# A change to a kernel

A Trainium2 kernel in raw Bass. Each change is traced through the code before it is run; then its result is given, and at the end why.

## The inputs

From the reference program:

~~~python
kernel_name = 'mk_early_fusion_d1_tok_img256_r4_c5a8d3'
~~~

The reference program's inputs, by name, type and shape:

~~~text
x: float32 [4, 64, 128, 64]
txt: float32 [4, 128, 64]
L0_tok_W: float32 [64, 1152]
L0_attn_W_in: float32 [128, 64]
L0_attn_conv_w: float32 [64, 1, 4]
L0_attn_conv_b: float32 [64]
L0_attn_W_bc: float32 [128, 64]
L0_attn_b_bc: float32 [128]
L0_attn_W_lam: float32 [64, 64]
L0_attn_b_lam: float32 [64]
L0_attn_A: float32 [64, 64]
L0_attn_W_out: float32 [64, 64]
L0_ffn_Wq_pk: float32 [64, 512]
L0_ffn_pk_keys: float32 [2, 64, 8, 32]
L0_ffn_Wq: float32 [64, 512]
L0_ffn_keys_table: float32 [32768, 64]
L0_ffn_values_table: float32 [32768, 64]
L0_ffn_Wo: float32 [512, 64]
~~~

## The kernel

This version passes the check below. Parts that the changes do not touch are left out, as marked.

~~~python
from contextlib import ExitStack
import numpy as np
import concourse.bass as bass
from concourse import mybir
F32 = mybir.dt.float32
BF16 = mybir.dt.bfloat16
U32 = mybir.dt.uint32
ALU = mybir.AluOpType
ACT = mybir.ActivationFunctionType
AX = mybir.AxisListType
P = 128
BATCH, CHANNELS, TIME, VARS = 4, 64, 128, 64
PATCH, STRIDE = 16, 8
PATCHES = TIME // STRIDE
FREQS = PATCH // 2 + 1
DIM = 64
TEXT = 128
TOKENS = VARS * PATCHES
LEN = TOKENS + TEXT
TILES = LEN // P
STATE = 64
TAPS = 4
PAIRS = STATE // 2
CHUNKS = 3
CH = LEN // CHUNKS
UNITS = CHUNKS * PAIRS
LAG = 4
HEAD_TICKS = PAIRS + LAG
SCAN_TICKS = UNITS + 2 * LAG
HEADS = 8
KEYS = 64
TOP = 16
FOLDED = TOP // 2
KEYDIM = 32
ROW = 2 * DIM
LIMITS = [TOP // (a + 1) for a in range(TOP)]
PLACES = [sum(LIMITS[:a]) for a in range(TOP)]
CANDS = sum(LIMITS)
LOWEST = float(np.finfo(np.float32).min)
MASKED = -1e30
LN_EPS = 1e-5
DECAY_EPS = 1e-6
NORMS = [("in", 0), ("out", 0), ("in", 1), ("in", 2), ("out", 1), ("out", 2)]
PARTS = 3
PICKS = 4
CREDIT = 2
RANK_STEPS = 25
TICKS = ((5, 5, 5, 4), (6, 6, 5, 0), (4, 4, 4, 4), (4, 4, 4, 4), (0, 0, 0, 0),
         (0, 4, 4, 4), (4, 4, 4, 3), (3, 3, 3, 0), (0, 0, 0, 0))
FOLLOWING = {
    (0, 1): [("front", 2, 0)], (0, 2): [("front", 2, 1)], (0, 3): [("front", 2, 2)], (1, 0): [("front", 2, 3)],
    (1, 2): [("out", 1, 0)], (1, 3): [("out", 1, 1), ("out", 1, 2)],
    (3, 3): [("out", 2, 0)], (4, 0): [("out", 2, 1), ("out", 2, 2)],
    (4, 1): [("tok", 0, 0)], (4, 2): [("tok", 1, 0)], (4, 3): [("front", 0, 0), ("front", 0, 1)],
    (5, 0): [("front", 0, 2), ("front", 0, 3)],
    (7, 2): [("out", 0, 0)], (7, 3): [("out", 0, 1), ("out", 0, 2)],
    (8, 0): [("front", 1, 0)], (8, 1): [("front", 1, 1)], (8, 2): [("front", 1, 2)], (8, 3): [("front", 1, 3)],
}
OWN = (("front", 2), ("out", 1), ("out", 2))
def attended(t, s):
    if s:
        return t, s - 1
    return (t - 1, HEADS // 2 - 1) if t else None
def stages(kind):
    if kind == "first":
        for half in range(2):
            yield "tok", half, 0
        for part in range(4):
            yield "front", 0, part
        yield "keys", 0, 0
        yield "ticks", 0, range(HEAD_TICKS)
        for part in range(3):
            yield "out", 0, part
        yield "sim", 0, 0
        for s in range(4):
            yield "rank", 0, s
        yield "sim", 1, 0
        for part in range(4):
            yield "front", 1, part
        yield "step", 0, (0, range(HEAD_TICKS, HEAD_TICKS + TICKS[0][0]))
        yield "query", 0, 0
        return
    ahead = kind == "turn"
    tick = HEAD_TICKS + TICKS[0][0]
    for t in range(TILES):
        for s in range(t == 0, HEADS // 2):
            n = TICKS[t][s] if ahead or tick < SCAN_TICKS else 0
            yield "step", t, (s, range(tick, tick + n))
            tick += n
            if s == 0:
                yield "finish", t - 1, 0
                yield "query", t, 0
            for stage in FOLLOWING.get((t, s), ()):
                if ahead or stage[:2] in OWN:
                    yield stage
        if ahead or t + 2 < TILES:
            yield "sim", t + 2, 0
    if ahead:
        yield "step", TILES, (0, range(tick, tick + TICKS[0][0]))
    else:
        yield "step", TILES - 1, (HEADS // 2, range(0))
    yield "finish", TILES - 1, 0
    if ahead:
        yield "query", TILES, 0
    yield "close", TILES - 1, 0
# ... lines 106 to 135 left out
    def __init__(self, sem, lists):
        self.sem = sem
        self.at = {kind: {key: i for i, key in enumerate(steps)} for kind, steps in lists.items()}
        self.first, self.turn = len(lists["first"]), len(lists["turn"])
    def before(self, kind, b, key):
        i = self.at[kind][key]
        return i if kind == "first" else b * self.turn + (self.first + i)
    def after(self, kind, b, key):
        i = self.at[kind][key] + 1 if key else 0
        return i if kind == "first" else b * self.turn + (self.first + i)
def program(nc, x, text, text_t, w_tok, dft, w_in, conv_w, conv_b, w_bc, b_bc, w_lam, b_lam, decay, w_out,
            w_qpk, keys, w_q, tables, w_o, ident_d, fold_d, causal_d, out):
    kinds = ("first", "turn", "last")
    with ExitStack() as ctx:
        def sb(name, shape, dt=F32):
            return ctx.enter_context(nc.sbuf_tensor(name, shape, dt))
        def ps(name, shape):
            return ctx.enter_context(nc.psum_tensor(name, shape, F32))
        def sem(name):
            return ctx.enter_context(nc.semaphore(name))
        wide = ps("wide", [P, 3, 512])
        small = ps("small", [P, 512])
        attn = ps("attn", [P, 512])
        bwide = ps("bwide", [P, 512])
        cwide = ps("cwide", [P, 512])
        ysum = ps("ysum", [P, 512])
        wide_flat = wide[:].rearrange("p a b -> p (a b)")
        ident = sb("ident", [P, P])
        fold = sb("fold", [P, DIM])
        causal = sb("causal", [P, P])
        dft_s = sb("dft_s", [2 * FREQS, PATCH])
        mean_w = sb("mean_w", [DIM, DIM])
        one_eps = sb("one_eps", [P, 1])
        ln_eps = sb("ln_eps", [P, 1])
        w_eff = sb("w_eff", [P, STRIDE, DIM])
        win = sb("win", [DIM, 3, DIM])
        cw = sb("cw", [P, TAPS])
        cb = sb("cb", [P, 1])
        wbc = sb("wbc", [DIM, P])
        bbc = sb("bbc", [P, 1])
        wlam = sb("wlam", [DIM, 2, DIM])
        blam = sb("blam", [P, 1])
        nblam = sb("nblam", [P, 1])
        wout = sb("wout", [P, DIM])[DIM:P, :]
        coef = sb("coef", [P, PAIRS])
        coef2 = sb("coef2", [P, PAIRS])
        wcomb = sb("wcomb", [DIM, 2 * HEADS * KEYS])
        wq = sb("wq", [DIM, HEADS * DIM])
        wo = sb("wo", [P, HEADS * DIM // P, DIM])
        head_base = sb("head_base", [P, HEADS], U32)
        place = sb("place", [P, CANDS], U32)
        h_both = sb("h_both", [P, LEN])
        h_t, h1_t = h_both[0:DIM, :], h_both[DIM:P, :]
        upad = sb("upad", [P, LEN + TAPS - 1])
        x_c = upad[0:DIM, TAPS - 1:]
        bc_f = sb("bc_f", [P, CH])
        bc_t = sb("bc_t", [P, PARTS, LEN], BF16)
        u_t = sb("u_t", [P, LEN])
        sig = sb("sig", [P, LEN])
        xn_gate = sb("xn_gate", [P, LEN])
        xn_t, gate = xn_gate[0:DIM, :], xn_gate[DIM:P, :]
        carry = sb("carry", [P, PAIRS])
        gy = sb("gy", [P, CH])[DIM:P, :]
        arena = sb("arena", [P, 12 * CH])
        x2 = arena[:, 0:64 * VARS].rearrange("p (t v) -> p t v", v=VARS)
        def ring(first, n):
            return [arena[:, (first + i) * CH:(first + i + 1) * CH] for i in range(n)]
        lam_r, v_r, z_r, hs_r, cy_r = ring(0, 3), ring(3, 3), ring(6, 2), ring(8, 2), ring(10, 2)
        xc, sq, rr = (sb(name, [DIM, CH])[:] for name in ("xc", "sq", "rr"))
        pick = [sb(f"pick{i}", [P, 2, DIM], BF16) for i in range(PICKS)]
        sims = sb("sims", [P, 2 * HEADS, KEYS])
        top_v = sb("top_v", [P, 2 * HEADS, TOP])
        top_i = sb("top_i", [P, 2 * HEADS, TOP], U32)
        idx1 = sb("idx1", [P, HEADS, TOP])
        cand = sb("cand", [P, HEADS, CANDS])
        cand_i = sb("cand_i", [P, HEADS, CANDS])
        best = sb("best", [P, HEADS, TOP])
        best_at = sb("best_at", [P, HEADS, TOP], U32)
        hot = sb("hot", [P, 2, TOP, CANDS])
# ... lines 215 to 220 left out
        rows = sb("rows", [P, HEADS, TOP, ROW])
# ... lines 222 to 239 left out
        def x_place(kind, half):
            return x2_late if kind == "first" and half else x2
# ... lines 242 to 250 left out
        wide_filled = Count(sem("wide_filled"), {k: wide_steps(k) for k in kinds})
        wide_drained = Count(sem("wide_drained"), {k: wide_steps(k) for k in kinds})
        small_filled = Count(sem("small_filled"), {k: small_steps(k, True) for k in kinds})
        small_drained = Count(sem("small_drained"), {k: small_steps(k, False) for k in kinds})
        squared = sem("squared")
        log_ready = sem("log_ready")
        inv_ready = sem("inv_ready")
        newton = sem("newton")
        normed = sem("normed")
        convolved = sem("convolved")
        u_copied = sem("u_copied")
        sig_exp = sem("sig_exp")
        bc_rounded = sem("bc_rounded")
        bc_rest = sem("bc_rest")
        sig_step = sem("sig_step")
        lam_ready = sem("lam_ready")
        lam2_ready = sem("lam2_ready")
        z_log = sem("z_log")
        picked = sem("picked")
        z_ready = sem("z_ready")
        b_ready = sem("b_ready")
        c_ready = sem("c_ready")
        bu_ready = sem("bu_ready")
        scaled = sem("scaled")
        scanned = sem("scanned")
        carried = sem("carried")
        cy_ready = sem("cy_ready")
        y_summed = sem("y_summed")
        gated = sem("gated")
        h1_copied = sem("h1_copied")
        rank_step = sem("rank_step")
# ... lines 282 to 306 left out
        ]
        def ring_free(eng, s, value):
            if not isinstance(value, int) or value > 0:
                eng.wait_ge(s, value)
        def plain(eng):
            eng.sem_inc(passed, 1)
        def norm_of(i, where, c):
            return len(NORMS) * i + NORMS.index((where, c))
        def cols_of(c):
            return slice(c * CH, (c + 1) * CH)
        def tick_batch(b, v):
            return (b, v) if v < SCAN_TICKS else (b + 1, v - SCAN_TICKS)
        def unit_at(v, behind):
            head = v < HEAD_TICKS
            u = v - behind - (0 if head else LAG)
            return u if (0 if head else PAIRS) <= u < (PAIRS if head else UNITS) else None
        block = ctx.enter_context(nc.Block())
        @block.sync
        def _(sync):
            for dst, src in ((dft_s[:], dft), (w18, w_tok)):
                sync.dma_start(dst, src).then_inc(fourier_in, 16)
            for dst, src in loads:
                sync.dma_start(dst, src).then_inc(weights_in, 16)
            def load_half(kind, b, i, half):
                lo = 64 * half
                place = x_place(kind, half)
                if half and kind != "first":
                    sync.wait_ge(wide_filled.sem, wide_filled.after(kind, b, ("tok", 0)))
                elif not half:
                    ring_free(sync, y_summed, UNITS * i)
                sync.dma_start(place[0:CHANNELS, :, :], x[i, :, lo:lo + 64, :]).then_inc(x_in[half], 16)
                if half == 0:
                    sync.dma_start(place[CHANNELS:P, :, :],
                                   x[i, :, STRIDE:STRIDE + 64, :]).then_inc(x_in[0], 16)
                    ring_free(sync, h1_copied, CHUNKS * i)
                    sync.dma_start(h_t[:, TOKENS:LEN], text_t[i]).then_inc(text_in, 16)
                else:
                    last = 64 - STRIDE
                    sync.dma_start(place[CHANNELS:P, 0:last, :],
                                   x[i, :, lo + STRIDE:TIME, :]).then_inc(x_in[1], 16)
                    sync.dma_start(place[CHANNELS:P, last:64, :],
                                   x[i, :, TIME - 1:TIME, :].broadcast_to([CHANNELS, STRIDE, VARS])
                                   ).then_inc(x_in[1], 16)
            def store(b, t):
                sync.wait_ge(out_ready, TILES * b + t + 1 + CREDIT)
                sync.dma_start(out[b, t * P:(t + 1) * P, :], out_s[:]).then_inc(stored, 16)
            sync.sem_inc(stored, 16 * CREDIT)
            for half in range(2):
                load_half("first", 0, 0, half)
            for b in range(BATCH - 1):
                for t in range(TILES):
                    if t in (3, 4):
                        load_half("turn", b, b + 1, t - 3)
                    store(b, t)
            for t in range(TILES):
                store(BATCH - 1, t)
            sync.wait_ge(stored, 16 * (TILES * BATCH + CREDIT))
        @block.gpsimd
        def _(pool):
            nc.gpsimd.iota(head_base[:], [[KEYS * KEYS, HEADS]], base=0,
                           channel_multiplier=0).then_inc(pos_ready, 1)
            nc.gpsimd.iota(place[:], [[1, CANDS]], base=0, channel_multiplier=0).then_inc(pos_ready, 1)
            pool.wait_ge(wide_filled.sem, wide_filled.after("first", 0, "wcomb"))
            pool.wait_ge(set_up, SETUP_STEPS)
            def gather(b):
                for t in range(TILES):
                    g = TILES * b + t
                    for h in range(HEADS):
                        pool.wait_ge(row_i_ready, HEADS // 2 * g + h // 2 + 1)
                        pool.wait_ge(rows_summed[h], g + CREDIT)
                        plain(pool)
                        for j in range(TOP):
                            at = h * TOP + j
                            nc.gpsimd.indirect_dma_start(
                                rows[:, h, j, :], None, tables,
                                bass.IndirectOffsetOnAxis(ap=row_i[:, t % 3, at:at + 1], axis=0),
                            ).then_inc(gathered[h], 16)
            for b in range(BATCH - 1):
                gather(b)
            gather(BATCH - 1)
        @block.scalar
        def _(act):
            nc.scalar.preload_act_table_set(EXP_AND_LN)
            act.wait_ge(weights_in, 16 * len(loads))
            act.wait_ge(set_up, 2)
            nc.scalar.activation(sp[1], sp[0], ACT.Exp).then_inc(spread, 1)
            act.wait_ge(wide_filled.sem, wide_filled.after("first", 0, "weff"))
            nc.scalar.copy(w_eff[:].rearrange("p k o -> p (k o)"), wide_flat[:, 0:512]).then_inc(wide_drained.sem, 1)
            act.wait_ge(set_up, SETUP_STEPS)
            def keys_copy():
                act.wait_ge(wide_filled.sem, wide_filled.after("first", 0, "wcomb"))
                nc.scalar.copy(wcomb[:], wide_flat[0:DIM, 0:1024]).then_inc(wide_drained.sem, 1)
            def full(kind, b, key):
                act.wait_ge(wide_filled.sem, wide_filled.after(kind, b, key))
            def inverse_root(kind, b, i, where, c):
                n = norm_of(i, where, c)
                full(kind, b, (where, c, "var"))
                nc.scalar.activation(sq, wide[0:DIM, 0, 0:CH], ACT.Ln, bias=ln_eps[0:DIM, :]).then_inc(log_ready, 1)
                act.wait_ge(log_ready, n + 1)
                nc.scalar.activation(sq, sq, ACT.Exp, scale=-0.5).then_inc(inv_ready, 1)
            def tok(kind, b, i, half):
                full(kind, b, ("tok", half))
                if half == 0:
                    ring_free(act, h1_copied, CHUNKS * i)
                dst = h_t[:, 0:TOKENS].rearrange("o (v n) -> o n v", n=PATCHES)[:, 8 * half:8 * half + 8, :]
                src = wide[0:DIM, 0, :].rearrange("o (n v) -> o n v", v=VARS)
                nc.scalar.copy(dst, src).then_inc(wide_drained.sem, 1)
            def front(kind, b, i, c, part):
                if part == 1:
                    inverse_root(kind, b, i, "in", c)
                elif part == 2:
                    full(kind, b, ("in", c, "proj"))
                    nc.scalar.copy(upad[:, TAPS - 1:][:, cols_of(c)], wide[:, 1, 0:CH]).then_inc(u_copied, 1)
                    nc.scalar.activation(gate[:, cols_of(c)], wide[DIM:P, 0, 0:CH], ACT.Gelu
                                         ).then_inc(wide_drained.sem, 1)
                    nc.scalar.preload_act_table_set(EXP_AND_LN)
                elif part == 3:
                    full(kind, b, ("in", c, "gates"))
                    nc.scalar.activation(sig[:, cols_of(c)], wide[:, 1, 0:CH], ACT.Exp, bias=nblam[:], scale=-1.0
                                         ).then_inc(sig_exp, 1)
                    nc.scalar.activation(bc_f[:], wide[:, 0, 0:CH], ACT.Identity, bias=bbc[:]
                                         ).then_inc(wide_drained.sem, 1)
                    act.wait_ge(wide_drained.sem, wide_drained.after(kind, b, ("in", c, "gates")))
                    nc.scalar.copy(bc_t[:, 0, cols_of(c)], bc_f[:]).then_inc(bc_rounded, 1)
                    act.wait_ge(bc_rest, 2 * (CHUNKS * i + c) + 1)
                    nc.scalar.copy(bc_t[:, 1, cols_of(c)], bc_f[:]).then_inc(bc_rounded, 1)
            def tick(i, v):
                u = unit_at(v, 0)
                if u is None:
                    return
                c, p = divmod(u, PAIRS)
                done = UNITS * i + u
                s = sig[:, c * CH:(c + 1) * CH]
                if p == 0:
                    act.wait_ge(sig_step, 2 * (CHUNKS * i + c) + 2)
                ring_free(act, c_ready, done - PICKS + 1)
                nc.scalar.copy(pick[u % PICKS][:], fold[:, 2 * p:2 * p + 2].unsqueeze(2).broadcast_to([P, 2, DIM])
                               ).then_inc(picked, 1)
                ring_free(act, scanned, done - 2)
                nc.scalar.activation(lam_r[u % 3], s, ACT.Exp, scale=coef[:, p:p + 1]).then_inc(lam_ready, 1)
                ring_free(act, scaled, done - 1)
                nc.scalar.activation(z_r[u % 2], s, ACT.Exp, scale=coef2[:, p:p + 1]).then_inc(lam2_ready, 1)
                act.wait_ge(lam2_ready, done + 1)
                nc.scalar.activation(z_r[u % 2], z_r[u % 2], ACT.Ln, bias=one_eps[:], scale=-1.0
                                     ).then_inc(z_log, 1)
                act.wait_ge(z_log, done + 1)
                nc.scalar.activation(z_r[u % 2], z_r[u % 2], ACT.Exp, scale=0.5).then_inc(z_ready, 1)
            def out_of_scan(kind, b, i, c, part):
                if part == 2:
                    inverse_root(kind, b, i, "out", c)
                    act.wait_ge(normed, norm_of(i, "out", c) + 1)
                    nc.scalar.copy(h1_t[:, cols_of(c)], h_t[:, cols_of(c)]).then_inc(h1_copied, 1)
            def query(kind, b, t):
                act.wait_ge(small_filled.sem, small_filled.after(kind, b, ("q", t)))
                nc.scalar.mul(q_t[:].rearrange("p a t -> p (a t)"), small[:], DIM ** -0.5
                              ).then_inc(small_drained.sem, 1)
                act.wait_ge(small_filled.sem, small_filled.after(kind, b, ("res", t)))
                act.wait_ge(out_ready, TILES * b + t - 1 + CREDIT)
                nc.scalar.copy(res[:, t % 3, :], small[:, 0:DIM]).then_inc(small_drained.sem, 1)
            def sim(kind, b, t, g):
                full(kind, b, ("sim", t))
                ring_free(act, rank_step, RANK_STEPS * g)
                nc.scalar.copy(sims[:].rearrange("p g k -> p (g k)"), wide_flat[:, 0:1024]
                               ).then_inc(wide_drained.sem, 1)
            def exponentials(g):
                act.wait_ge(shifted, g + 1)
                ring_free(act, weight_ready, g)
                nc.scalar.activation(expo[:], best[:], ACT.Exp).then_inc(expo_ready, 1)
            def exponential_row(g, t, h):
                act.wait_ge(max_ready, HEADS * g + h + 1)
                nc.scalar.activation(prob[:, 0:(t + 1) * P], wide_flat[:, 0:(t + 1) * P], ACT.Exp,
                                     bias=nmax[:, h:h + 1], accum_out=rsum[:, h:h + 1]
                                     ).then_inc(wide_drained.sem, 1)
            def turned_copy(kind, b, t, h):
                full(kind, b, ("turned", t, h))
                n = (t + 1) * P
                nc.scalar.copy(prob_t[:, 0:n], wide_flat[:, 0:n]).then_inc(wide_drained.sem, 1)
            def weigh(g, t, h):
                act.wait_ge(weight_ready, g + 1)
                act.wait_ge(gathered[h], 16 * TOP * (g + 1))
                for j in range(TOP):
                    last = nc.scalar.mul(rows[:, h, j, :], rows[:, h, j, :], weight[:, t % 3, h, j:j + 1])
                last.then_inc(weighted_odd, 1)
            def row_copy(g, t, h):
                act.wait_ge(rows_summed[h], g + 1 + CREDIT)
                nc.scalar.copy(vals[:, t % TILES, h, :], small[:, DIM:ROW])
                nc.scalar.copy(k_nat[:, h % 2, :], small[:, 0:DIM]).then_inc(small_drained.sem, 1)
# ... lines 494 to 498 left out
                def scan(k):
                    if k < len(ticks):
                        tick(*tick_batch(b, ticks[k]))
# ... lines 502 to 523 left out
            def finish(g):
                act.wait_ge(o_turned, g + 1)
                nc.scalar.copy(o_t[:].rearrange("p c t -> p (c t)"), attn[:]).then_inc(o_t_ready, 1)
            def turn(kind, b):
                for name, a, n in stages(kind):
                    i = b if kind == "first" or (name, a) in OWN else b + 1
                    if name == "keys":
                        keys_copy()
                    elif name == "tok":
                        tok(kind, b, i, a)
                    elif name == "front":
                        front(kind, b, i, a, n)
                    elif name == "ticks":
                        for v in n:
                            tick(0, v)
                    elif name == "out":
                        out_of_scan(kind, b, i, a, n)
                    elif name == "query":
                        query(kind, b, a)
                    elif name == "sim":
                        sim(kind, b, a, TILES * b + a)
                    elif name == "rank" and n == 3:
                        exponentials(0)
                    elif name == "step":
                        step(kind, b, a, *n)
                    elif name == "finish":
                        finish(TILES * b + a)
            turn("first", 0)
            for b in range(BATCH - 1):
                turn("turn", b)
            turn("last", BATCH - 1)
        @block.vector
        def _(dve):
            nc.vector.memset(mean_w[:], 1.0 / DIM)
            nc.vector.memset(upad[:, 0:TAPS - 1], 0.0)
            nc.vector.memset(one_eps[:], 1.0 + DECAY_EPS)
            nc.vector.memset(ln_eps[:], LN_EPS)
            dve.wait_ge(weights_in, 16 * len(loads))
            count = [0]
            def step(ins):
                count[0] += 1
                ins.then_inc(set_up, 1)
                dve.wait_ge(set_up, count[0])
# ... lines 567 to 584 left out
            def full(kind, b, key):
                dve.wait_ge(wide_filled.sem, wide_filled.after(kind, b, key))
            def centre(kind, b, i, where, c):
                full(kind, b, (where, c, "mean"))
                ring_free(dve, normed, norm_of(i, where, c))
                nc.vector.tensor_tensor(xc, h_t[:, cols_of(c)], wide[0:DIM, 0, 0:CH], ALU.subtract
                                        ).then_inc(wide_drained.sem, 1)
                dve.wait_ge(wide_drained.sem, wide_drained.after(kind, b, (where, c, "mean")))
                nc.vector.tensor_tensor(sq, xc, xc, ALU.mult).then_inc(squared, 1)
            def scale(kind, b, i, where, c, dst):
                n = norm_of(i, where, c)
                full(kind, b, (where, c, "var"))
                dve.wait_ge(inv_ready, n + 1)
                nc.vector.tensor_tensor(rr, sq, sq, ALU.mult).then_inc(newton, 1)
                dve.wait_ge(newton, 3 * n + 1)
                nc.vector.scalar_tensor_tensor(rr, wide[0:DIM, 0, 0:CH], LN_EPS, rr, ALU.add, ALU.mult
                                               ).then_inc(wide_drained.sem, 1)
                dve.wait_ge(wide_drained.sem, wide_drained.after(kind, b, (where, c, "var")))
                nc.vector.tensor_scalar(rr, rr, -0.5, 1.5, ALU.mult, ALU.add).then_inc(newton, 1)
                dve.wait_ge(newton, 3 * n + 2)
                nc.vector.tensor_tensor(rr, rr, sq, ALU.mult).then_inc(newton, 1)
                dve.wait_ge(newton, 3 * n + 3)
                nc.vector.tensor_tensor(dst, xc, rr, ALU.mult).then_inc(normed, 1)
            def front(kind, b, i, c, part):
                done = CHUNKS * i + c
# ... lines 610 to 614 left out
                elif part == 2:
                    dve.wait_ge(u_copied, done + 1)
                    lo = c * CH
                    nc.vector.tensor_scalar(u_t[:, cols], upad[:, lo:lo + CH], cw[:, 0:1], cb[:, 0:1],
                                            ALU.mult, ALU.add).then_inc(convolved, 1)
                    for k in range(1, TAPS):
                        dve.wait_ge(convolved, TAPS * done + k)
                        nc.vector.scalar_tensor_tensor(u_t[:, cols], upad[:, lo + k:lo + k + CH], cw[:, k:k + 1],
                                                       u_t[:, cols], ALU.mult, ALU.add).then_inc(convolved, 1)
                else:
                    dve.wait_ge(sig_exp, done + 1)
                    nc.vector.tensor_scalar(sig[:, cols], sig[:, cols], 1.0, None, ALU.add).then_inc(sig_step, 1)
                    dve.wait_ge(sig_step, 2 * done + 1)
                    nc.vector.reciprocal(sig[:, cols], sig[:, cols]).then_inc(sig_step, 1)
                    dve.wait_ge(bc_rounded, 2 * done + 1)
                    nc.vector.tensor_tensor(bc_f[:], bc_f[:], bc_t[:, 0, cols], ALU.subtract).then_inc(bc_rest, 1)
                    dve.wait_ge(bc_rounded, 2 * done + 2)
                    nc.vector.tensor_tensor(bc_t[:, 2, cols], bc_f[:], bc_t[:, 1, cols], ALU.subtract
                                            ).then_inc(bc_rest, 1)
                    dve.wait_ge(convolved, TAPS * done + TAPS)
                    plain(dve)
            def tick(i, v):
                u = unit_at(v, 1)
                if u is not None:
                    c = u // PAIRS
                    done = UNITS * i + u
                    dve.wait_ge(b_ready, done + 1)
                    ring_free(dve, scanned, done - 2)
                    nc.vector.tensor_tensor(v_r[u % 3], bwide[:, 0:CH], u_t[:, c * CH:(c + 1) * CH],
                                            ALU.mult).then_inc(bu_ready, 1)
                u = unit_at(v, 4)
                if u is not None:
                    p = u % PAIRS
                    done = UNITS * i + u
                    dve.wait_ge(scanned, done + 1)
                    nc.vector.tensor_copy(carry[:, p:p + 1], hs_r[u % 2][:, CH - 1:CH]).then_inc(carried, 1)
                    dve.wait_ge(c_ready, done + 1)
                    ring_free(dve, y_summed, done - 1)
                    nc.vector.tensor_tensor(cy_r[u % 2], hs_r[u % 2], cwide[:, 0:CH], ALU.mult
                                            ).then_inc(cy_ready, 1)
                u = unit_at(v, 2)
                if u is not None:
                    done = UNITS * i + u
                    dve.wait_ge(bu_ready, done + 1)
                    dve.wait_ge(z_ready, done + 1)
                    nc.vector.tensor_tensor(v_r[u % 3], z_r[u % 2], v_r[u % 3], ALU.mult).then_inc(scaled, 1)
                u = unit_at(v, 3)
                if u is not None:
                    c, p = divmod(u, PAIRS)
                    done = UNITS * i + u
                    dve.wait_ge(scaled, done + 1)
                    dve.wait_ge(lam_ready, done + 1)
                    start = 0.0
                    if c:
                        start = carry[:, p:p + 1]
                        dve.wait_ge(carried, UNITS * i + u - PAIRS + 1)
                    ring_free(dve, cy_ready, done - 1)
                    nc.vector.tensor_tensor_scan(hs_r[u % 2], lam_r[u % 3], v_r[u % 3], start,
                                                 ALU.mult, ALU.add).then_inc(scanned, 1)
            def out_of_scan(kind, b, i, c, part):
                cols = cols_of(c)
                if part == 0:
                    dve.wait_ge(y_summed, UNITS * i + (c + 1) * PAIRS)
                    nc.vector.tensor_tensor(gy, gate[:, cols], ysum[DIM:P, 0:CH], ALU.mult).then_inc(gated, 1)
                    dve.wait_ge(small_filled.sem, small_filled.after(kind, b, ("out", c)))
                    nc.vector.tensor_tensor(h_t[:, cols], h_t[:, cols], small[0:DIM, 0:CH], ALU.add
# ... lines 681 to 688 left out
                def after(ins):
                    count[0] += 1
                    ins.then_inc(rank_step, 1)
                    dve.wait_ge(rank_step, first + count[0])
                    plain(dve)
# ... lines 694 to 761 left out
            def rows_0(kind, b, t, g, after):
                row_numbers(t, (0,), after)
            def rows_1(kind, b, t, g, after):
                row_numbers(t, (1, 2), after)
            def rows_2(kind, b, t, g, after):
                row_numbers(t, (3,), after)
# ... lines 768 to 774 left out
            RANK_PIECES = (first_eight, next_eight, best_pairs, rows_0, rows_1, rows_2, softmax)
            RANK_AT = (0, 2, 6, 11, 14, 20, 23, 25)
# ... lines 777 to 779 left out
                def scan(k):
                    if k < len(ticks):
                        tick(*tick_batch(b, ticks[k]))
# ... lines 783 to 788 left out
                def halve(h):
                    dve.wait_ge((weighted_even, weighted_odd)[h % 2], HEADS // 2 * g + h // 2 + 1)
                    nc.vector.tensor_tensor(rows[:, h, 0:FOLDED, :], rows[:, h, 0:FOLDED, :],
                                            rows[:, h, FOLDED:TOP, :], ALU.add).then_inc(halved, 1)
# ... lines 793 to 815 left out
            def row_max(kind, b, t, h):
                full(kind, b, ("score", t, h))
                nc.vector.tensor_reduce(nmax[:, h:h + 1], wide_flat[:, 0:(t + 1) * P], AX.X, ALU.max,
                                        negate=True).then_inc(max_ready, 1)
# ... lines 820 to 827 left out
            def close(g, t):
                dve.wait_ge(fin_filled, g + 1)
                dve.wait_ge(stored, 16 * (g + CREDIT))
                nc.vector.tensor_tensor(out_s[:], res[:, t % 3, :], attn[:, 0:DIM], ALU.add).then_inc(out_ready, 1)
            def turn(kind, b):
                for name, a, n in stages(kind):
                    i = b if kind == "first" or (name, a) in OWN else b + 1
                    if name == "front":
                        front(kind, b, i, a, n)
                    elif name == "ticks":
                        for v in n:
                            tick(0, v)
                    elif name == "out":
                        out_of_scan(kind, b, i, a, n)
                    elif name == "rank":
                        for piece in (2 * n, 2 * n + 1)[:1 + (n < 3)]:
                            rank(kind, b, a, a, piece)
                    elif name == "step":
                        step(kind, b, a, *n)
                    elif name == "finish":
                        finish(TILES * b + a)
                    elif name == "close":
                        close(TILES * b + a, a)
# ... lines 851 to 857 left out
        def _(pe):
            pe.wait_ge(fourier_in, 16 * 2)
            for o in range(DIM):
                for late in range(2):
                    dst = wide_flat[CHANNELS * late:CHANNELS * late + CHANNELS, 0:512]
                    mm = nc.tensor.matmul(dst.rearrange("p (k o) -> p k o", o=DIM)[:, :, o], w18[:, o, :],
                                          dft_s[:, STRIDE * late:STRIDE * late + STRIDE], start=True, stop=True)
            mm.then_inc(wide_filled.sem, 1)
            pe.wait_ge(weights_in, 16 * len(loads))
            pe.wait_ge(set_up, 1)
            def free_wide(kind, b, key):
                pe.wait_ge(wide_drained.sem, wide_drained.before(kind, b, key))
                plain(pe)
            def fold_keys():
                free_wide("first", 0, "wcomb")
                for q in range(2 * HEADS):
                    mm = nc.tensor.matmul(wide_flat[0:DIM, q * KEYS:(q + 1) * KEYS], wqpk_s[:, q, :],
                                          keys_s[:, q, :], start=True, stop=True)
                mm.then_inc(wide_filled.sem, 1)
            def free_small(kind, b, key):
                pe.wait_ge(small_drained.sem, small_drained.before(kind, b, key))
                plain(pe)
            def project(bank, parts, lhs, rhs):
                return nc.tensor.matmul(wide[parts, bank, 0:CH], lhs, rhs, start=True, stop=True)
            def mean_of(kind, b, i, where, c):
                free_wide(kind, b, (where, c, "mean"))
                project(0, slice(0, DIM), mean_w[:], h_t[:, cols_of(c)]).then_inc(wide_filled.sem, 1)
            def variance_of(kind, b, i, where, c):
                pe.wait_ge(squared, norm_of(i, where, c) + 1)
                free_wide(kind, b, (where, c, "var"))
                project(0, slice(0, DIM), mean_w[:], sq).then_inc(wide_filled.sem, 1)
            def tok(kind, b, i, half):
                pe.wait_ge(x_in[half], (32 + 16 * half) * (i + 1))
                free_wide(kind, b, ("tok", half))
                for k in range(STRIDE):
                    mm = nc.tensor.matmul(wide[0:DIM, 0, :], w_eff[:, k, :], x_place(kind, half)[:, k:64:STRIDE, :],
                                          start=(k == 0), stop=(k == STRIDE - 1))
                mm.then_inc(wide_filled.sem, 1)
            def front(kind, b, i, c, part):
                cols = cols_of(c)
                if part == 0:
# ... lines 899 to 903 left out
                elif part == 2:
                    pe.wait_ge(normed, norm_of(i, "in", c) + 1)
                    free_wide(kind, b, ("in", c, "proj"))
                    project(0, slice(DIM, P), win[:, 0, :], x_c[:, cols])
                    project(1, slice(0, P), win[:, 1:3, :], x_c[:, cols]).then_inc(wide_filled.sem, 1)
                else:
                    pe.wait_ge(convolved, TAPS * (CHUNKS * i + c) + TAPS)
                    free_wide(kind, b, ("in", c, "gates"))
                    project(0, slice(0, P), wbc[:], u_t[0:DIM, cols])
                    project(1, slice(0, P), wlam[:], u_t[0:DIM, cols]).then_inc(wide_filled.sem, 1)
            def spread_state(dst, rows, u, c):
                for part in range(PARTS):
                    mm = nc.tensor.matmul(dst[:, 0:CH], pick[u % PICKS][rows, :, :].rearrange("p a b -> p (a b)"),
                                          bc_t[rows, part, c * CH:(c + 1) * CH], start=(part == 0),
                                          stop=(part == PARTS - 1))
                return mm
            def tick(i, v):
                u = unit_at(v, 0)
                if u is not None:
                    ring_free(pe, bu_ready, UNITS * i + u)
                    pe.wait_ge(picked, UNITS * i + u + 1)
                    if u % PAIRS == 0:
                        pe.wait_ge(bc_rest, 2 * (CHUNKS * i + u // PAIRS) + 2)
                    plain(pe)
                    spread_state(bwide, slice(0, STATE), u, u // PAIRS).then_inc(b_ready, 1)
                u = unit_at(v, 3)
                if u is not None:
                    ring_free(pe, cy_ready, UNITS * i + u)
                    plain(pe)
                    spread_state(cwide, slice(STATE, P), u, u // PAIRS).then_inc(c_ready, 1)
                u = unit_at(v, LAG)
                if u is not None:
                    c, p = divmod(u, PAIRS)
                    pe.wait_ge(cy_ready, UNITS * i + u + 1)
                    if p == 0:
                        ring_free(pe, gated, CHUNKS * i + c)
                    nc.tensor.matmul(ysum[DIM:P, 0:CH], fold[:], cy_r[u % 2], start=(p == 0),
                                     stop=(p == PAIRS - 1)).then_inc(y_summed, 1)
            def out_of_scan(kind, b, i, c, part):
                if part == 0:
                    pe.wait_ge(gated, CHUNKS * i + c + 1)
                    free_small(kind, b, ("out", c))
                    nc.tensor.matmul(small[0:DIM, 0:CH], wout, gy, start=True, stop=True
# ... lines 947 to 952 left out
            def query(kind, b, t):
# ... lines 954 to 956 left out
                for hp in range(HEADS // 2):
                    mm = nc.tensor.matmul(small[:, hp * P:(hp + 1) * P], wq[:, hp * P:(hp + 1) * P],
                                          xn_t[:, tile], start=True, stop=True)
                mm.then_inc(small_filled.sem, 1)
                pe.wait_ge(h1_copied, CHUNKS * b + t // 3 + 1)
                free_small(kind, b, ("res", t))
                nc.tensor.transpose(small[:, 0:DIM], h1_t[:, tile], ident[DIM:P, DIM:P]
                                    ).then_inc(small_filled.sem, 1)
            def sim(kind, b, t, i):
                pe.wait_ge(normed, norm_of(i, "out", t % TILES // 3) + 1)
                free_wide(kind, b, ("sim", t))
                for n in range(2):
                    mm = nc.tensor.matmul(wide[:, n, :], xn_t[:, (t % TILES) * P:(t % TILES + 1) * P],
                                          wcomb[:, n * 512:(n + 1) * 512], start=True, stop=True)
                mm.then_inc(wide_filled.sem, 1)
            def scores(kind, b, t, h):
                hp, half = h // 2, DIM * (h % 2)
# ... lines 974 to 981 left out
            def turned(kind, b, t, h):
                free_wide(kind, b, ("turned", t, h))
                for j in range(t + 1):
                    mm = nc.tensor.transpose(wide_flat[:, j * P:(j + 1) * P], prob[:, j * P:(j + 1) * P], ident[:])
                mm.then_inc(wide_filled.sem, 1)
# ... lines 987 to 1006 left out
                def scan(k):
                    if k < len(ticks):
                        tick(*tick_batch(b, ticks[k]))
# ... lines 1010 to 1045 left out
            def turn(kind, b):
                for name, a, n in stages(kind):
                    i = b if kind == "first" or (name, a) in OWN else b + 1
                    if name == "keys":
                        fold_keys()
                    elif name == "tok":
                        tok(kind, b, i, a)
                    elif name == "front":
                        front(kind, b, i, a, n)
                    elif name == "ticks":
                        for v in n:
                            tick(0, v)
                    elif name == "out":
                        out_of_scan(kind, b, i, a, n)
                    elif name == "query":
                        query(kind, b, a)
                    elif name == "sim":
                        sim(kind, b, a, b + a // TILES)
                    elif name == "step":
                        step(kind, b, a, *n)
                    elif name == "finish":
                        finish(TILES * b + a)
# ... lines 1068 to 1073 left out
EXP_AND_LN = "natural_log_exp_and_others"
SERIES = (17, 15, 13, 11, 9, 7, 5, 3)
SETUP_STEPS = 12 + len(SERIES)
def dft_table():
    angle = 2 * np.pi * np.arange(FREQS)[:, None] * np.arange(PATCH)[None, :] / PATCH
    return (np.concatenate([np.cos(angle), -np.sin(angle)]) / np.sqrt(PATCH)).astype(np.float32)
def kernel(**inputs):
# ... lines 1081 to 1084 left out
    arrays = {
# ... lines 1086 to 1105 left out
        "fold_d": np.tile(np.eye(DIM, dtype=np.float32), (2, 1)),
# ... lines 1107 to 1110 left out
    args = {k[3:]: nc.dram_tensor(k, v.shape, mybir.dt.from_np(v.dtype), kind="ExternalInput").ap()
            for k, v in arrays.items()}
    args["out"] = nc.dram_tensor("out", (BATCH, LEN, DIM), F32, kind="ExternalOutput").ap()
# ... lines 1114 to 1117 left out
~~~

## The check

Each version is built for the chip and then run in the instruction-level simulator with its race detector on. The run must end, and the outputs must be finite and agree with the reference within bounds. A version can fail by a data race, a semaphore race, a deadlock, NaN or inf, wrong values, a read of memory that it has not written, or a refusal by the build. The simulator fills memory that was never written with NaN and refuses most reads of bytes that still belong to an earlier tile.

## Change 1, to the kernel above

~~~diff
--- before.py
+++ after.py
@@ -41,8 +41,7 @@
 LN_EPS = 1e-5
 DECAY_EPS = 1e-6
 NORMS = [("in", 0), ("out", 0), ("in", 1), ("in", 2), ("out", 1), ("out", 2)]
-PARTS = 3
-PICKS = 4
+SPREAD = 3
 CREDIT = 2
 RANK_STEPS = 25
 TICKS = ((5, 5, 5, 4), (6, 6, 5, 0), (4, 4, 4, 4), (4, 4, 4, 4), (0, 0, 0, 0),
@@ -156,15 +155,15 @@
         wide = ps("wide", [P, 3, 512])
         small = ps("small", [P, 512])
         attn = ps("attn", [P, 512])
-        bwide = ps("bwide", [P, 512])
-        cwide = ps("cwide", [P, 512])
         ysum = ps("ysum", [P, 512])
         wide_flat = wide[:].rearrange("p a b -> p (a b)")
+        bc_d = nc.dram_tensor("bc_rows", [2, P, CH], F32).ap()
         ident = sb("ident", [P, P])
         fold = sb("fold", [P, DIM])
         causal = sb("causal", [P, P])
         dft_s = sb("dft_s", [2 * FREQS, PATCH])
-        mean_w = sb("mean_w", [DIM, DIM])
+        mean_wout = sb("mean_wout", [P, DIM])
+        mean_w, wout = mean_wout[0:DIM, :], mean_wout[DIM:P, :]
         one_eps = sb("one_eps", [P, 1])
         ln_eps = sb("ln_eps", [P, 1])
         w_eff = sb("w_eff", [P, STRIDE, DIM])
@@ -176,7 +175,6 @@
         wlam = sb("wlam", [DIM, 2, DIM])
         blam = sb("blam", [P, 1])
         nblam = sb("nblam", [P, 1])
-        wout = sb("wout", [P, DIM])[DIM:P, :]
         coef = sb("coef", [P, PAIRS])
         coef2 = sb("coef2", [P, PAIRS])
         wcomb = sb("wcomb", [DIM, 2 * HEADS * KEYS])
@@ -189,7 +187,6 @@
         upad = sb("upad", [P, LEN + TAPS - 1])
         x_c = upad[0:DIM, TAPS - 1:]
         bc_f = sb("bc_f", [P, CH])
-        bc_t = sb("bc_t", [P, PARTS, LEN], BF16)
         u_t = sb("u_t", [P, LEN])
         sig = sb("sig", [P, LEN])
         xn_gate = sb("xn_gate", [P, LEN])
@@ -202,7 +199,8 @@
             return [arena[:, (first + i) * CH:(first + i + 1) * CH] for i in range(n)]
         lam_r, v_r, z_r, hs_r, cy_r = ring(0, 3), ring(3, 3), ring(6, 2), ring(8, 2), ring(10, 2)
         xc, sq, rr = (sb(name, [DIM, CH])[:] for name in ("xc", "sq", "rr"))
-        pick = [sb(f"pick{i}", [P, 2, DIM], BF16) for i in range(PICKS)]
+        b_ring = [sb(f"b_ring{i}", [P, CH])[:] for i in range(SPREAD)]
+        c_ring = [sb(f"c_ring{i}", [P, CH])[:] for i in range(SPREAD)]
         sims = sb("sims", [P, 2 * HEADS, KEYS])
         top_v = sb("top_v", [P, 2 * HEADS, TOP])
         top_i = sb("top_i", [P, 2 * HEADS, TOP], U32)
@@ -260,16 +258,14 @@
         convolved = sem("convolved")
         u_copied = sem("u_copied")
         sig_exp = sem("sig_exp")
-        bc_rounded = sem("bc_rounded")
-        bc_rest = sem("bc_rest")
+        bc_stored = sem("bc_stored")
+        b_in = [sem(f"b_in{i}") for i in range(SPREAD)]
+        c_in = [sem(f"c_in{i}") for i in range(SPREAD)]
         sig_step = sem("sig_step")
         lam_ready = sem("lam_ready")
         lam2_ready = sem("lam2_ready")
         z_log = sem("z_log")
-        picked = sem("picked")
         z_ready = sem("z_ready")
-        b_ready = sem("b_ready")
-        c_ready = sem("c_ready")
         bu_ready = sem("bu_ready")
         scaled = sem("scaled")
         scanned = sem("scanned")
@@ -350,16 +346,50 @@
             def store(b, t):
                 sync.wait_ge(out_ready, TILES * b + t + 1 + CREDIT)
                 sync.dma_start(out[b, t * P:(t + 1) * P, :], out_s[:]).then_inc(stored, 16)
+            def keep_rows(kind, b, n):
+                sync.wait_ge(wide_drained.sem, wide_drained.after(kind, b, ("in", n % CHUNKS, "gates")))
+                ring_free(sync, cy_ready, (n - 1) * PAIRS)
+                sync.dma_start(bc_d[n % 2], bc_f[:]).then_inc(bc_stored, 16)
+            def spread_rows(ring, landed, first, i, u):
+                n, p = CHUNKS * i + u // PAIRS, u % PAIRS
+                pair = bc_d[n % 2, first + 2 * p:first + 2 * p + 2, :]
+                sync.dma_start(ring[(UNITS * i + u) % SPREAD], pair.unsqueeze(1).broadcast_to([2, DIM, CH])
+                               ).then_inc(landed[(UNITS * i + u) % SPREAD], 16)
+            def tick(i, v):
+                first = v in (0, HEAD_TICKS)
+                for u in [unit_at(v, behind) for behind in ((0, -1, -2) if first else (-2,))]:
+                    if u is not None:
+                        sync.wait_ge(bc_stored, 16 * (CHUNKS * i + u // PAIRS + 1))
+                        ring_free(sync, bu_ready, UNITS * i + u - SPREAD + 1)
+                        spread_rows(b_ring, b_in, 0, i, u)
+                u = unit_at(v, 1)
+                if u is not None:
+                    ring_free(sync, cy_ready, UNITS * i + u - SPREAD + 1)
+                    spread_rows(c_ring, c_in, STATE, i, u)
+            def turn(kind, b):
+                for name, a, n in stages(kind):
+                    i = b if kind == "first" or (name, a) in OWN else b + 1
+                    if name == "front" and n == 3:
+                        keep_rows(kind, b, CHUNKS * i + a)
+                    elif name == "ticks":
+                        for v in n:
+                            tick(0, v)
+                    elif name == "step":
+                        if n[0] == 0 and a in (3, 4) and kind == "turn":
+                            load_half(kind, b, b + 1, a - 3)
+                        for v in n[1]:
+                            tick(*tick_batch(b, v))
+                        if n[0] == 1 and a:
+                            store(b, a - 1)
+                    elif name == "close":
+                        store(b, a)
             sync.sem_inc(stored, 16 * CREDIT)
             for half in range(2):
                 load_half("first", 0, 0, half)
+            turn("first", 0)
             for b in range(BATCH - 1):
-                for t in range(TILES):
-                    if t in (3, 4):
-                        load_half("turn", b, b + 1, t - 3)
-                    store(b, t)
-            for t in range(TILES):
-                store(BATCH - 1, t)
+                turn("turn", b)
+            turn("last", BATCH - 1)
             sync.wait_ge(stored, 16 * (TILES * BATCH + CREDIT))
         @block.gpsimd
         def _(pool):
@@ -424,12 +454,9 @@
                     full(kind, b, ("in", c, "gates"))
                     nc.scalar.activation(sig[:, cols_of(c)], wide[:, 1, 0:CH], ACT.Exp, bias=nblam[:], scale=-1.0
                                          ).then_inc(sig_exp, 1)
+                    ring_free(act, bc_stored, 16 * (CHUNKS * i + c))
                     nc.scalar.activation(bc_f[:], wide[:, 0, 0:CH], ACT.Identity, bias=bbc[:]
                                          ).then_inc(wide_drained.sem, 1)
-                    act.wait_ge(wide_drained.sem, wide_drained.after(kind, b, ("in", c, "gates")))
-                    nc.scalar.copy(bc_t[:, 0, cols_of(c)], bc_f[:]).then_inc(bc_rounded, 1)
-                    act.wait_ge(bc_rest, 2 * (CHUNKS * i + c) + 1)
-                    nc.scalar.copy(bc_t[:, 1, cols_of(c)], bc_f[:]).then_inc(bc_rounded, 1)
             def tick(i, v):
                 u = unit_at(v, 0)
                 if u is None:
@@ -439,9 +466,6 @@
                 s = sig[:, c * CH:(c + 1) * CH]
                 if p == 0:
                     act.wait_ge(sig_step, 2 * (CHUNKS * i + c) + 2)
-                ring_free(act, c_ready, done - PICKS + 1)
-                nc.scalar.copy(pick[u % PICKS][:], fold[:, 2 * p:2 * p + 2].unsqueeze(2).broadcast_to([P, 2, DIM])
-                               ).then_inc(picked, 1)
                 ring_free(act, scanned, done - 2)
                 nc.scalar.activation(lam_r[u % 3], s, ACT.Exp, scale=coef[:, p:p + 1]).then_inc(lam_ready, 1)
                 ring_free(act, scaled, done - 1)
@@ -554,7 +578,7 @@
             turn("last", BATCH - 1)
         @block.vector
         def _(dve):
-            nc.vector.memset(mean_w[:], 1.0 / DIM)
+            nc.vector.memset(mean_w, 1.0 / DIM)
             nc.vector.memset(upad[:, 0:TAPS - 1], 0.0)
             nc.vector.memset(one_eps[:], 1.0 + DECAY_EPS)
             nc.vector.memset(ln_eps[:], LN_EPS)
@@ -626,11 +650,6 @@
                     nc.vector.tensor_scalar(sig[:, cols], sig[:, cols], 1.0, None, ALU.add).then_inc(sig_step, 1)
                     dve.wait_ge(sig_step, 2 * done + 1)
                     nc.vector.reciprocal(sig[:, cols], sig[:, cols]).then_inc(sig_step, 1)
-                    dve.wait_ge(bc_rounded, 2 * done + 1)
-                    nc.vector.tensor_tensor(bc_f[:], bc_f[:], bc_t[:, 0, cols], ALU.subtract).then_inc(bc_rest, 1)
-                    dve.wait_ge(bc_rounded, 2 * done + 2)
-                    nc.vector.tensor_tensor(bc_t[:, 2, cols], bc_f[:], bc_t[:, 1, cols], ALU.subtract
-                                            ).then_inc(bc_rest, 1)
                     dve.wait_ge(convolved, TAPS * done + TAPS)
                     plain(dve)
             def tick(i, v):
@@ -638,9 +657,9 @@
                 if u is not None:
                     c = u // PAIRS
                     done = UNITS * i + u
-                    dve.wait_ge(b_ready, done + 1)
+                    dve.wait_ge(b_in[done % SPREAD], 16 * (done // SPREAD + 1))
                     ring_free(dve, scanned, done - 2)
-                    nc.vector.tensor_tensor(v_r[u % 3], bwide[:, 0:CH], u_t[:, c * CH:(c + 1) * CH],
+                    nc.vector.tensor_tensor(v_r[u % 3], b_ring[done % SPREAD], u_t[:, c * CH:(c + 1) * CH],
                                             ALU.mult).then_inc(bu_ready, 1)
                 u = unit_at(v, 4)
                 if u is not None:
@@ -648,9 +667,9 @@
                     done = UNITS * i + u
                     dve.wait_ge(scanned, done + 1)
                     nc.vector.tensor_copy(carry[:, p:p + 1], hs_r[u % 2][:, CH - 1:CH]).then_inc(carried, 1)
-                    dve.wait_ge(c_ready, done + 1)
+                    dve.wait_ge(c_in[done % SPREAD], 16 * (done // SPREAD + 1))
                     ring_free(dve, y_summed, done - 1)
-                    nc.vector.tensor_tensor(cy_r[u % 2], hs_r[u % 2], cwide[:, 0:CH], ALU.mult
+                    nc.vector.tensor_tensor(cy_r[u % 2], hs_r[u % 2], c_ring[done % SPREAD], ALU.mult
                                             ).then_inc(cy_ready, 1)
                 u = unit_at(v, 2)
                 if u is not None:
@@ -881,11 +900,11 @@
                 return nc.tensor.matmul(wide[parts, bank, 0:CH], lhs, rhs, start=True, stop=True)
             def mean_of(kind, b, i, where, c):
                 free_wide(kind, b, (where, c, "mean"))
-                project(0, slice(0, DIM), mean_w[:], h_t[:, cols_of(c)]).then_inc(wide_filled.sem, 1)
+                project(0, slice(0, DIM), mean_w, h_t[:, cols_of(c)]).then_inc(wide_filled.sem, 1)
             def variance_of(kind, b, i, where, c):
                 pe.wait_ge(squared, norm_of(i, where, c) + 1)
                 free_wide(kind, b, (where, c, "var"))
-                project(0, slice(0, DIM), mean_w[:], sq).then_inc(wide_filled.sem, 1)
+                project(0, slice(0, DIM), mean_w, sq).then_inc(wide_filled.sem, 1)
             def tok(kind, b, i, half):
                 pe.wait_ge(x_in[half], (32 + 16 * half) * (i + 1))
                 free_wide(kind, b, ("tok", half))
@@ -911,26 +930,7 @@
                     free_wide(kind, b, ("in", c, "gates"))
                     project(0, slice(0, P), wbc[:], u_t[0:DIM, cols])
                     project(1, slice(0, P), wlam[:], u_t[0:DIM, cols]).then_inc(wide_filled.sem, 1)
-            def spread_state(dst, rows, u, c):
-                for part in range(PARTS):
-                    mm = nc.tensor.matmul(dst[:, 0:CH], pick[u % PICKS][rows, :, :].rearrange("p a b -> p (a b)"),
-                                          bc_t[rows, part, c * CH:(c + 1) * CH], start=(part == 0),
-                                          stop=(part == PARTS - 1))
-                return mm
             def tick(i, v):
-                u = unit_at(v, 0)
-                if u is not None:
-                    ring_free(pe, bu_ready, UNITS * i + u)
-                    pe.wait_ge(picked, UNITS * i + u + 1)
-                    if u % PAIRS == 0:
-                        pe.wait_ge(bc_rest, 2 * (CHUNKS * i + u // PAIRS) + 2)
-                    plain(pe)
-                    spread_state(bwide, slice(0, STATE), u, u // PAIRS).then_inc(b_ready, 1)
-                u = unit_at(v, 3)
-                if u is not None:
-                    ring_free(pe, cy_ready, UNITS * i + u)
-                    plain(pe)
-                    spread_state(cwide, slice(STATE, P), u, u // PAIRS).then_inc(c_ready, 1)
                 u = unit_at(v, LAG)
                 if u is not None:
                     c, p = divmod(u, PAIRS)
~~~

### Trace

1. Hunks in order.
- Constants: PARTS and PICKS go, SPREAD = 3 arrives.
- PSUM: bwide and cwide go. DRAM `bc_rows` [2, 128, 384] arrives.
- mean_w and wout become the two halves of mean_wout.
- SBUF: bc_t and pick go; b_ring and c_ring arrive, three [128, 384] buffers each.
- Semaphores: bc_rounded, bc_rest, picked, b_ready and c_ready go; bc_stored, b_in[3] and c_in[3] arrive.
- Sync queue: keep_rows, spread_rows, tick and turn are added. The stage walk replaces the plain load/store loop.
- Scalar: the bf16 split and the pick copy go; a bc_stored wait precedes the bc_f write.
- Vector: the bc_f subtractions go; the B and C products read the rings.
- Tensor: mean_w loses `[:]`; spread_state and its two uses go.

2. Sizes. TOKENS = 1024, LEN = 1152, CH = 384, UNITS = 96, HEAD_TICKS = 36, SCAN_TICKS = 104. Per partition the rings add 6 × 1536 = 9216 bytes. bc_t frees 6912, pick 1024, and the merged weight tile 256. The net growth is 1024 bytes; the full total cannot be formed. PSUM shrinks by two banks.

3. Is the merged weight tile safe? The memset covers partitions 0-63 through `mean_w`; wout covers 64-127, as its old slice did, and keeps its name. The load list is left out, but the name resolves to the same shape. The byte ranges are disjoint.

4. Are the rows and operands right? B takes rows 2p and 2p+1, C takes 64+2p and 65+2p, each repeated over 64 partitions. That matches the 2 × 64 layout of the old pick. The source is [2, 64, 384] against a [128, 384] destination: equal element counts, and no printed line decides whether the builder accepts unequal ranks. Both product operands are fp32 in SBUF and start at partition 0, so Vector may read them. The outer dimension of 2 confines the DMA to few engines by the Trainium skill's DMA page, which costs speed only.

5. Can bc_f or bc_rows be overwritten early? Scalar waits `bc_stored` ≥ 16n before writing chunk n, so stores 0..n-1 have landed. keep_rows waits for the gates drain of chunk n, so only one store is in flight on bc_stored. For n = 2 it waits cy_ready ≥ 32, after which every reader of chunk 0 has landed: Vector waited on c_in for each C row, and on b_in for the earlier B product. For n = 3 the threshold is 64. Both halves of the DRAM buffer close.

6. Can a landing semaphore mix two DMAs? Unit d uses slot d % 3 and the consumer waits 16(d//3 + 1). For d = 3, B issue waits bu_ready ≥ 1, which implies unit 0 landed and was read. C uses cy_ready ≥ 1 likewise. The numbering stays continuous across batches. One transfer per semaphore is in flight, as the skill's DMA page asks.

7. Does the lookahead cover the head? At v = 0 Sync issues B units 0, 1, 2; at v = 1 unit 3, after bu_ready ≥ 1, which Vector reaches at its tick 1. At v = 29 it issues unit 31; v = 30 gives 32, outside the head, so None. C unit v-1 needs cy_ready ≥ v-3, met by Vector's tick v. Vector's own tick v needs B unit v-1 and C unit v-4, both issued at Sync tick v-3. No cycle arises among these.

8. Does the second part start correctly? At v = 36 behinds 0, -1, -2 give units 32, 33, 34, after keep_rows for chunk 1. In the turn list, ticks 41-54 fall in t = 0, 55-71 in t = 1, 72-87 in t = 2, 88-103 in t = 3. Unit 64 is issued at v = 66, in step (1, 1); chunk 2 is kept after (1, 0). That order holds.

9. What does the moved load wait for? Sync now runs `if n[0] == 0 and a in (3, 4) and kind == "turn": load_half(kind, b, b + 1, a - 3)` before `for v in n[1]: tick(...)`. For b = 0, a = 3 this is half 0 with i = 1, so load_half takes `elif not half: ring_free(sync, y_summed, UNITS * i)`, a wait for y_summed ≥ 96. The callee was written for a queue with nothing else to feed.

10. Can y_summed reach 96 while Sync stands there? y_summed rises by one per unit. Unit 95 is summed at Tensor tick v - 4 - 4 = 95, so v = 103. At step (3, 0) Sync has run ticks only through 87. The last B unit issued is 87 + 2 - 4 = 85; the last C unit is 87 - 1 - 4 = 82. B unit 86 comes from Sync tick 88, behind the blocked wait.

11. Follow Vector. Tick 88 finishes cy of unit 80 and tick 90 that of unit 82. At tick 91 the first action is B unit 91 - 1 - 4 = 86, with `dve.wait_ge(b_in[86 % 3], 16 * (86 // 3 + 1))`, slot 2, value 464. Slot 2 has received units 2, 5, ..., 83, which is 28 transfers, or 448. No other queue writes b_ring or increments b_in, so Vector stops. Then cy_ready stays at 83 at most and y_summed cannot pass 83. Sync needs 96. The cycle is closed on every schedule.

12. Could the old arrangement explain the wait away? Before the change the spread came from Tensor, so a Sync queue parked on y_summed starved nobody. No lines outside Sync now issue the spread. The half-1 load at t = 4 comes after tick 103 and would be fine, but it is never reached.

13. Do the stores fail earlier? Store t-1 follows the ticks of step (t, 1), and the final store sits at close. Those for tiles 0 and 1 precede step (3, 0). Vector's step is partly left out, so its exact close position is unseen; the counts of nine stores per batch agree.

14. Weighing. Unequal DMA ranks and the unseen space total are build risks without a printed line against them. The ring, DRAM and bc_f reuses close. The Sync wait for 96 sums before issuing the rows that sums 87 to 96 need is certain in the first turn. The forecast is a hang with Sync on y_summed and Vector on b_in[2].

Verdict before the run: it deadlocks (chance of passing: 3 in 100).

### Result

The version deadlocked.

~~~text
DeadlockException: Deadlock detected!
simulate(): machine quiescent with 47 timeline(s) still parked — deadlock:
  core 0 I-18058: parked on SemWait { wait: SyncWait { sync_type: semaphore, id: 135, ant_name: Some("scanned"), wait_mode: sem_ge_imm, wait_value: Some(85), wait_reg: None }, receive_overhead_ns: 8 }
  core 0 I-28049: parked on SemWait { wait: SyncWait { sync_type: semaphore, id: 124, ant_name: Some("b_in2"), wait_mode: sem_ge_imm, wait_value: Some(464), wait_reg: None }, receive_overhead_ns: 11 }
  core 0 I-3771: parked on SemWait { wait: SyncWait { sync_type: semaphore, id: 144, ant_name: Some("row_i_ready"), wait_mode: sem_ge_imm, wait_value: Some(17), wait_reg: None }, receive_overhead_ns: 8 }
  core 0 I-42705: parked on SemWait { wait: SyncWait { sync_type: semaphore, id: 137, ant_name: Some("cy_ready"), wait_mode: sem_ge_imm, wait_value: Some(84), wait_reg: None }, receive_overhead_ns: 29 }
[cut]
~~~

## Trying a fix

Steps 9 to 11 found this: `b_in2` ≥ 464 is Vector waiting for B unit 86; `cy_ready` ≥ 84 is Tensor wanting unit 83, and `scanned` ≥ 85 is Scalar at unit 87. Sync's own line is likely in the cut part. The load must follow Sync tick 103.

~~~diff
--- before.py
+++ after.py
@@ -376,6 +376,6 @@
                             tick(0, v)
                     elif name == "step":
-                        if n[0] == 0 and a in (3, 4) and kind == "turn":
-                            load_half(kind, b, b + 1, a - 3)
+                        if n[0] in (0, 2) and a == 4 and kind == "turn":
+                            load_half(kind, b, b + 1, n[0] // 2)
                         for v in n[1]:
                             tick(*tick_batch(b, v))
~~~

Half 0 now waits at step (4, 0), after Sync has issued every row through tick 103, so 96 sums can complete; Tensor needs it only after (4, 1). Half 1 at (4, 2) follows store 3, the old load and store order, and precedes its use. No count or space changes. Remaining risks are left-out close positions and a race in the later batches that the deadlock hid; the printed ring and DRAM waits close there. Chance of passing: 84 in 100.

The patched version passed the check.

The run confirms that the move ends the deadlock and that no race or wrong value shows in the later batches; the patched version was not run on a chip. "The load must follow Sync tick 103" is too strict: C unit 95 goes out at tick 100. Any place on Sync after tick 100 has all the rows of the 96 sums ahead of it. The fault is cured and the change kept. On Sync nothing runs between the ticks of step (3, 3) and step (4, 0), so the patched load stands directly behind tick 103. Half 1's move was not tested alone.

## Why change 1 failed

The rule comes from the code: one queue is one instruction stream, so a blocking wait must not stand ahead of the DMAs that its count depends on. The `y_summed` wait stood in the first kernel too, where Tensor spread the rows and Sync fed no ring.

A chip would hang too, since the skill's DMA page puts a DMA's semaphore wait on the issuing sequencer before dispatch.

The trace in hindsight. The forecast was right, and steps 9 to 11 decided it. Step 14's "the rows that sums 87 to 96 need" covers B only: C stopped at unit 82, so sums 84 to 96 lack rows.

Step 12's "would be fine" about the half-1 load rests on left-out parts of step and was not run; the patched version moves that load to (4, 2) as well. The run settles step 4's doubt over unequal ranks and step 2's over space, because the version was built and simulated. The patched version keeps both constructs. Step 13 named its left-out lines.

To carry over. When a queue is made to feed a ring, recheck each wait on it, old or new: the awaited count must be reachable without any transfer that stands behind that wait on the same queue.
